# A change to a kernel

A Trainium2 kernel in raw Bass. Each change is traced through the code before it is run; then its result is given, and at the end why.

## The inputs

The reference program's inputs, by name, type and shape:

~~~text
x: float32 [32, 128, 128]
condB_deltat: float32 [32]
itok_B_0_6: int32 [32]
L0_cond_amplitudes: float32 [64]
L0_cond_frequencies: float32 [64]
L0_ffn_weight: float32 [128, 128]
L0_ffn_aux_weight1: float32 [128, 128]
L0_ffn_aux_weight2: float32 [128, 128]
L0_ffn_bias: float32 [128]
L1_cond_down_w: float32 [8, 128, 128]
L1_cond_down_b: float32 [8, 128]
L1_cond_up_w: float32 [8, 128, 128]
L1_cond_up_b: float32 [8, 128]
L1_cond_ln_g: float32 [8, 128]
L1_cond_ln_b: float32 [8, 128]
L1_ffn_Wr: float32 [8, 128]
L1_ffn_br: float32 [8]
L1_ffn_W1: float32 [8, 512, 128]
L1_ffn_b1: float32 [8, 512]
L1_ffn_W2: float32 [8, 128, 512]
L1_ffn_b2: float32 [8, 128]
~~~

## The kernel

This version passes the check below. Parts that the changes do not touch are left out, as marked.

~~~python
from contextlib import ExitStack
import concourse.bass as bass
from concourse import mybir
P = 128
BATCHES = 32
TOKENS = BATCHES * P
EXPERTS = 8
PROFILES = 8
FF = 512
CHUNKS = FF // P
GB = 4
GROUPS = BATCHES // GB
GN = GB * P
PART = 2 * GB
PITCH = TOKENS + P
# ... lines 16 to 21 stand in the diff
ID = 2 * P
NO_TOKEN = float(1 << 20)
CW = 260
# ... lines 25 to 35 left out
SP, PE, DVE = mybir.EngineType.SP, mybir.EngineType.PE, mybir.EngineType.DVE
ROUND = 1.5 * 2.0 ** 23
def adaln_moe(nc, xT, w0, bias0, waves, prof, cond, wr, br, w1, w2, b2, out):
    rows_d = nc.dram_tensor("expert_rows", (DUMMY + P, ROW), F32).ap()
    out_rows = out.rearrange("b s d -> (b s) d")
    with ExitStack() as ctx:
        def sb(name, shape, dt=F32):
            return ctx.enter_context(nc.sbuf_tensor(name, shape, dt))
        def sem(name):
            return ctx.enter_context(nc.semaphore(name))
# ... lines 46 to 57 left out
        ident = sb("ident", [P, P])
        swap = sb("swap", [P, P])
        before = sb("before", [P, P], BF16)
# ... lines 61 to 69 left out
        ang, turns, red, cosr, sin_t, cos_t, amp_t = (trig[:, i, :] for i in range(7))
        cs = sb("cs", [P, 2, BATCHES])
        rot_c = sb("rot_c", [P, 2, GB, P])
        rot = sb("rot", [P, 2, GB, P])
# ... lines 74 to 81 left out
        stats = sb("stats", [P, 2, GB, 6])
# ... lines 83 to 89 left out
        first = sb("first", [P, GB])
# ... lines 91 to 94 left out
        slot = sb("slot", [P, BATCHES], I32)
# ... lines 96 to 105 left out
        pastw = sb("pastw", [1, TILES, EXPERTS])
        tsum = sb("tsum", [1, TILES])
        esum = sb("esum", [1, TILES])
        pad_row = sb("pad_row", [1, EXPERTS], I32)
        tile_e = sb("tile_e", [1, TILES], I32)
        tile_r = sb("tile_r", [1, TILES], I32)
        rows = sb("rows", [P, 3, ROW])
        ids = sb("ids", [P, 6], I32)
        zero_i = sb("zero_i", [P, 1], I32)
        tileT = sb("tileT", [P, 3, P])
# ... lines 116 to 134 stand in the diff
        d_small = sem("d_small")
        d_x = [sem(f"d_x{g}") for g in range(GROUPS)]
        d_cond = [sem(f"d_cond{g}") for g in range(GROUPS)]
        d_experts = sem("d_experts")
        d_scatter = sem("d_scatter")
        d_late = sem("d_late")
# ... lines 141 to 147 stand in the diff
        s_wp = sem("s_wp")
        s_wpc = sem("s_wpc")
        s_chain = sem("s_chain")
        s_red = sem("s_red")
        s_amp = sem("s_amp")
        s_cs = sem("s_cs")
# ... lines 154 to 159 stand in the diff
        s_h = sem("s_h")
        s_tanh = sem("s_tanh")
        s_x1T = sem("s_x1T")
# ... lines 163 to 165 left out
        s_zc = sem("s_zc")
        s_y = sem("s_y")
        s_yc = sem("s_yc")
# ... lines 169 to 173 left out
        s_yhat = sem("s_yhat")
        s_nT = sem("s_nT")
        s_nTc = sem("s_nTc")
        s_nr = sem("s_nr")
        s_nrc = sem("s_nrc")
# ... lines 179 to 189 left out
        s_tiles = sem("s_tiles")
# ... lines 191 to 196 left out
        s_hloc = sem("s_hloc")
        s_hhic = sem("s_hhic")
        s_out = sem("s_out")
        s_res = sem("s_res")
        s_taken = sem("s_taken")
        s_resid = sem("s_resid")
        PICKS = 5
        N_CONST = 18
        N_ALL = N_CONST + 1
        block = ctx.enter_context(nc.Block(no_gpsimd_drain=True))
        def loaded(engine, table, first, high, n=3):
            at = slice(first, first + n) if isinstance(first, int) else bass.ds(first, n)
            return nc.values_load_multi_w_load_instructions(
                table[0:1, at], engines=(engine,), min_val=0, max_val=high,
# ... lines 211 to 221 stand in the diff
            sp.dma_start(prof_s[:, :], prof.rearrange("(a n) -> a n", a=1)).then_inc(d_prof, 16)
            sp.dma_start(x1T[:, 0, :], xT[:, 0:GN]).then_inc(d_x[0], 16)
            sp.dma_start(x1T[:, 1, :], xT[:, GN:2 * GN]).then_inc(d_x[1], 16)
            sp.wait_ge(d_prof, 16)
            for g in range(GROUPS):
                profiles = nc.values_load_multi_w_load_instructions(
                    prof_s[0:1, g * GB:(g + 1) * GB], engines=(SP,), min_val=0, max_val=PROFILES - 1)[1]
                for b, p in enumerate(profiles, g * GB):
# ... lines 230 to 233 left out
            sp.dma_start(w1_s[:, :, 0:EB], w1).then_inc(d_experts, 16)
            sp.dma_start(w1_s[:, :, EB:EW], b2.partition_broadcast(P)).then_inc(d_experts, 16)
            sp.dma_start(w2_s[:, :, :, :], w2).then_inc(d_experts, 16)
            def load_rows(k, r):
                sp.dma_start(rows[:, k, :], rows_d[bass.ds(r, P), :]).then_inc(d_rows[k], 16)
            sp.wait_ge(s_tiles, 1)
            starts = loaded(SP, tile_r, 0, DUMMY)
            sp.wait_ge(d_scatter, 16 * SOONER * GB)
            for t in range(3):
                load_rows(t, starts[t])
            def slot_free(tiles_done):
                sp.wait_ge(s_tT, tiles_done)
                sp.wait_ge(s_taken, tiles_done)
                sp.wait_ge(s_resid, tiles_done)
# ... lines 248 to 266 left out
            sp.wait_ge(s_tiles, 2)
            sp.wait_ge(d_late, 16 * (BATCHES - SOONER * GB))
# ... lines 269 to 272 left out
        def _(pool):
# ... lines 274 to 287 left out
            def amplitudes(part):
                at = slice(part * PART, (part + 1) * PART)
                pool.tensor_tensor(amp_t[:, at], amp_s.broadcast_to((P, PART)), delta_s[:, at], ALU.pow)\
                    .then_inc(s_amp, 1)
            def cos_part(g):
                pool.wait_ge(s_cs, 2 * (g * GB // PART + 1))
                if g >= 2:
                    pool.wait_ge(s_rot, GB * (g - 1))
                pool.tensor_tensor(rot_c[:, g % 2, :, :], ident[:, :].unsqueeze(1).broadcast_to((P, GB, P)),
                                   cs[:, 0, g * GB:(g + 1) * GB].unsqueeze(2).broadcast_to((P, GB, P)),
                                   ALU.mult).then_inc(s_rotc, 1)
# ... lines 299 to 302 left out
            def routing_constants():
                pool.affine_select(out=before[:, :], in_=before[:, :], compare_op=ALU.is_gt, fill=0.0, base=0,
                                   pattern=[[1, P]], channel_multiplier=-1).then_inc(s_const, 1)
                pool.memset(pad[:, ID:ID + 1].bitcast(I32), int(NO_TOKEN)).then_inc(s_const, 1)
                pool.iota(falling[:, :, :], pattern=[[0, GB], [-1, EXPERTS]], base=EXPERTS, channel_multiplier=0,
                          allow_small_or_imprecise_dtypes=True).then_inc(s_const, 1)
                pool.iota(area[:, :], pattern=[[PITCH, EXPERTS]], base=0, channel_multiplier=0,
                          allow_small_or_imprecise_dtypes=True).then_inc(s_const, 1)
                pool.iota(tau[:, :], pattern=[[1, TILES]], base=0, channel_multiplier=0,
                          allow_small_or_imprecise_dtypes=True).then_inc(s_const, 1)
                pool.iota(tau128[:, :], pattern=[[P, TILES]], base=0, channel_multiplier=0,
                          allow_small_or_imprecise_dtypes=True).then_inc(s_const, 1)
                pool.memset(payload[:, :, ID:ROW], 0.0).then_inc(s_const, 1)
                pool.memset(ones_8[:, :], 1.0).then_inc(s_const, 1)
                pool.memset(zero_i[:, :], 0).then_inc(s_const, 1)
                pool.wait_ge(s_const, N_CONST)
                pool.iota(payload[:, :, ID].bitcast(I32), pattern=[[P, BATCHES]], base=0, channel_multiplier=1)\
                    .then_inc(s_const, 1)
                pool.dma_start(rows_d[DUMMY:DUMMY + P, :], pad[:, :]).then_inc(d_dummy, 16)
            def add_x(g):
                pool.wait_ge(s_tanh, g + 1)
                pool.wait_ge(s_u, g + 1)
                pool.tensor_tensor(x1T[:, g, :], x1T[:, g, :], tanh_s[:, g % 2, :], ALU.add).then_inc(s_x1T, 1)
            def deviation(g):
                pool.wait_ge(s_var, g + 1)
                pool.tensor_tensor(rstd[:, g % 2, :], vareps[:, g % 2, :], neg_half[:, :], ALU.pow)\
                    .then_inc(s_rstd, 1)
            def scatter(g, batches=range(GB)):
                pool.wait_ge(s_slot, g + 1)
                pool.wait_ge(s_nrc, g + 1)
                pool.wait_ge(s_x1c, g + 1)
                pool.wait_ge(s_const, N_ALL)
                for b in (g * GB + i for i in batches):
                    pool.indirect_dma_start(
                        out=rows_d, out_offset=bass.IndirectOffsetOnAxis(ap=slot[:, b:b + 1], axis=0),
                        in_=payload[:, b, :], in_offset=None)\
                        .then_inc(d_scatter if g < SOONER else d_late, 16)
            last_token = pool.to_reg(TOKENS - 1)
            def take_ids(k, i, arrivals):
                pool.wait_ge(d_rows[k], arrivals)
                pool.tensor_tensor(ids[:, i:i + 1], rows[:, k, ID:ID + 1].bitcast(I32), zero_i[:, :], ALU.add)\
                    .then_inc(s_taken, 1)
            def store(k, i):
                pool.indirect_dma_start(
# ... lines 347 to 391 stand in the diff
            act.wait_ge(s_const, 6)
            nc.scalar.activation(warm[:, 0:1], neg_half[:, 0:1], ACT.Sin)
            act.dma_start(bias0_s[:, :], bias0.rearrange("(p a) -> p a", a=1)).then_inc(d_small, 16)
            act.dma_start(wr_s[:, :], wr).then_inc(d_small, 16)
            act.dma_start(br_s[:, :], br.partition_broadcast(P)).then_inc(d_small, 16)
            act.wait_ge(s_t1, 1)
            nc.scalar.activation(t1[:, :], ps_u[:, 0:P], ACT.Copy).then_inc(s_t1c, 1)
            act.wait_ge(s_wp, 1)
            nc.scalar.activation(wp[:, :], ps_h[:, 0:P], ACT.Copy).then_inc(s_wpc, 1)
            act.wait_ge(s_chain, 6)
# ... lines 402 to 407 stand in the diff
                    act.wait_ge(s_h, g - 1)
                nc.scalar.activation(u[:, g % 2, :], ps_u[:, :], ACT.Copy).then_inc(s_uc, 1)
            def tanh(g):
                act.wait_ge(s_h, g + 1)
                if g >= 2:
                    act.wait_ge(s_x1T, g - 1)
                nc.scalar.activation(tanh_s[:, g % 2, :], ps_h[:, :], ACT.Tanh, bias=bias0_s[:, 0:1])\
                    .then_inc(s_tanh, 1)
            def copy_x1(g):
                act.wait_ge(s_x1, g + 1)
                nc.scalar.activation(payload[:, g * GB:(g + 1) * GB, P:2 * P],
                                     ps_x1[:, :].rearrange("p (b d) -> p b d", b=GB), ACT.Copy).then_inc(s_x1c, 1)
            def relu_z(g):
                act.wait_ge(s_z, g + 1)
                if g >= 2:
                    act.wait_ge(s_y, g - 1)
                for b in range(g * GB, g * GB + GB):
                    op = nc.scalar.activation(zT[:, g % 2, cols(b)], ps_z[:, cols(b)], ACT.Relu,
                                              bias=cond_s[:, b, 2 * P:2 * P + 1])
                op.then_inc(s_zc, 1)
            def gain(g):
                act.wait_ge(s_nT, g + 1)
                if g >= 2:
                    act.wait_ge(s_log, g - 1)
                for b in range(g * GB, g * GB + GB):
                    op = nc.scalar.activation(xnT[:, g % 2, cols(b)], ps_n[:, cols(b)], ACT.Identity,
                                              scale=cond_s[:, b, 2 * P + 2:2 * P + 3],
                                              bias=cond_s[:, b, 2 * P + 3:2 * P + 4])
                op.then_inc(s_nTc, 1)
            def copy_xn(g):
                act.wait_ge(s_nr, g + 1)
                nc.scalar.activation(payload[:, g * GB:(g + 1) * GB, 0:P],
                                     ps_nr[:, :].rearrange("p (b d) -> p b d", b=GB), ACT.Copy).then_inc(s_nrc, 1)
            def copy_tile(k, tiles_done):
                act.wait_ge(s_tT, tiles_done)
                nc.scalar.activation(tileT[:, k, :], ps_t[:, k * P:(k + 1) * P], ACT.Copy).then_inc(s_tTc, 1)
            def relu_lo(k, tiles_done):
                act.wait_ge(s_hlo, tiles_done)
                for c in range(CHUNKS // 2):
                    op = nc.scalar.activation(hT[:, k, c * P:(c + 1) * P], ps_lo[:, c * P:(c + 1) * P],
# ... lines 448 to 465 stand in the diff
            relu_lo((TILES - 1) % 3, TILES)
        @block.tensor
        def _(pe):
            def keep_clock(bank_free, n):
                for _ in range(n):
                    nc.tensor.matmul(bank_free[:, 0:P], ones_b[:, :], ones_b[:, :], start=True, stop=True)
            pe.wait_ge(s_const, 6)
            keep_clock(ps_z, 24)
# ... lines 474 to 477 left out
            nc.tensor.matmul(ps_h[:, 0:P], w0_s[:, 0, :], t1[:, :], start=True, stop=True).then_inc(s_wp, 1)
            keep_clock(ps_z, 6)
            pe.wait_ge(s_wpc, 1)
            pe.wait_ge(s_const, 9)
            def mul_w(g):
# ... lines 483 to 491 left out
            def rotate(g):
                pe.wait_ge(s_uc, g + 1)
                pe.wait_ge(s_rot, GB * (g + 1))
                if g >= 1:
                    pe.wait_ge(s_tanh, g)
                for i in range(GB):
                    op = nc.tensor.matmul(ps_h[:, i * P:(i + 1) * P], u[:, g % 2, i * P:(i + 1) * P],
                                          rot[:, g % 2, i, :], start=True, stop=True)
                op.then_inc(s_h, 1)
            def turn_x1(g):
                pe.wait_ge(s_x1T, g + 1)
                if g >= 1:
                    pe.wait_ge(s_x1c, g)
                pe.wait_ge(s_uc, min(g + 2, GROUPS))
                for i in range(GB):
                    op = nc.tensor.transpose(ps_x1[:, i * P:(i + 1) * P], x1T[:, g, i * P:(i + 1) * P], ident[:, :])
                op.then_inc(s_x1, 1)
            def down(g):
                pe.wait_ge(d_cond[g], 16 * GB)
# ... lines 511 to 518 stand in the diff
                op.then_inc(s_z, 1)
            def up(g):
                pe.wait_ge(s_zc, g + 1)
                if g >= 1:
                    pe.wait_ge(s_yc, GB * g)
                for b in range(g * GB, g * GB + GB):
                    op = nc.tensor.matmul(ps_y[:, cols(b)], cond_s[:, b, P:2 * P], zT[:, g % 2, cols(b)],
                                          start=True, stop=True)
                op.then_inc(s_y, 1)
            def turn_y(g):
                pe.wait_ge(s_yc, GB * (g + 1))
                if g >= 2:
                    pe.wait_ge(s_yhat, g - 1)
                for i in range(GB):
                    op = nc.tensor.transpose(ps_yr[g % 2][:, i * P:(i + 1) * P], yT[:, g % 2, i * P:(i + 1) * P],
                                             ident[:, :])
                op.then_inc(s_yr, 1)
# ... lines 536 to 542 stand in the diff
                op.then_inc(s_nT, 1)
            def route(g):
                pe.wait_ge(s_nTc, g + 1)
                if g >= 1:
                    pe.wait_ge(s_slot, g)
                for i in range(GB):
# ... lines 549 to 557 stand in the diff
                op.then_inc(s_nr, 1)
            def prefix(g):
                pe.wait_ge(s_onehot, g + 1)
                pe.wait_ge(s_const, N_CONST)
# ... lines 562 to 574 left out
                if g in (SOONER - 1, GROUPS - 1):
                    pe.wait_ge(s_seen, g + 2)
                    op = nc.tensor.matmul(ps_cnt, ones_b[:, :], seen[:, (g + 1) % 2, :], start=True, stop=True,
                                          skip_group_check=True)
                op.then_inc(s_pre, 1)
# ... lines 580 to 585 stand in the diff
                for half, used, done in ((ps_lo, s_hloc, s_hlo), (ps_hi, s_hhic, s_hhi)):
                    if read is not None:
                        pe.wait_ge(used, read)
                    for c in range(CHUNKS // 2) if half is ps_lo else range(CHUNKS // 2, CHUNKS):
                        op = nc.tensor.matmul(half[:, c * P:(c + 1) * P], stage[:, k, c * P:(c + 1) * P],
                                              tileT[:, k, :], start=True, stop=True)
                    op.then_inc(done, 1)
            def output(k, e, tiles_ready, freed=None):
                pe.wait_ge(s_hloc, tiles_ready)
                pe.wait_ge(s_hhic, tiles_ready)
                if freed is not None:
                    pe.wait_ge(s_res, freed)
                for c in range(CHUNKS):
                    w2_e = w2_s[:, bass.ds(e, 1), c, :].rearrange("p a d -> p (a d)")
                    op = nc.tensor.matmul(ps_out[k][:, 0:P], hT[:, k, c * P:(c + 1) * P], w2_e,
# ... lines 601 to 637 stand in the diff
                        hidden((k + 1) % 3, j * 3 + (k + 2), j * 3 + (k + 1))
                        turn_tile((k + 2) % 3, j * 16 + (16 if k == 0 else 32))
# ... lines 640 to 646 stand in the diff
            hidden((TILES - 2) % 3, TILES - 1, TILES - 2)
            turn_tile((TILES - 1) % 3, 16 * (TILES // 3))
            output((TILES - 3) % 3, expert[0], TILES - 2, TILES - 5)
            hidden((TILES - 1) % 3, TILES, TILES - 1)
            output((TILES - 2) % 3, expert[1], TILES - 1, TILES - 4)
            output((TILES - 1) % 3, expert[2], TILES, TILES - 3)
        @block.vector
        def _(dve):
# ... lines 655 to 666 left out
            nc.vector.scalar_tensor_tensor(out=red, in0=turns, scalar=-TWO_PI_C, in1=ang,
                                           op0=ALU.mult, op1=ALU.add).then_inc(s_red, 1)
# ... lines 669 to 671 left out
            nc.vector.tensor_scalar(turns, red, -1.0, None, ALU.mult).then_inc(s_red, 1)
            dve.wait_ge(s_red, 3)
            nc.vector.tensor_tensor(ang, red, turns, ALU.max).then_inc(s_red, 1)
            dve.wait_ge(s_red, 4)
            nc.vector.tensor_scalar(cosr, ang, -1.0, 1.5707963267948966, ALU.mult, ALU.add).then_inc(s_chain, 1)
            dve.wait_ge(s_sin, 2)
            def tables(part):
                dve.wait_ge(s_amp, part + 1)
                for row, wave in enumerate((cos_t, sin_t)):
                    at = slice(part * PART, (part + 1) * PART)
                    nc.vector.tensor_tensor(cs[:, row, at], wave[:, at], amp_t[:, at], ALU.mult).then_inc(s_cs, 1)
            def build_rot(g, i):
# ... lines 684 to 691 stand in the diff
                b = g * GB + i
                nc.vector.scalar_tensor_tensor(out=rot[:, g % 2, i, :], in0=swap[:, :],
                                               scalar=cs[:, 1, b:b + 1], in1=rot_c[:, g % 2, i, :],
                                               op0=ALU.mult, op1=ALU.add).then_inc(s_rot, 1)
            def add_y(g, i):
# ... lines 697 to 702 left out
                nc.vector.scalar_tensor_tensor(out=yT[:, g % 2, cols(b)], in0=ps_y[:, cols(b)],
                                               scalar=cond_s[:, b, 2 * P + 1:2 * P + 2],
                                               in1=x1T[:, g, cols(b)], op0=ALU.add, op1=ALU.add).then_inc(s_yc, 1)
            def moments(g):
# ... lines 707 to 714 left out
            def add_eps(g):
                dve.wait_ge(s_mv, g + 1)
                nc.vector.tensor_scalar(vareps[:, g % 2, :], mv[:, g % 2, :, 1], EPS, None, ALU.add)\
                    .then_inc(s_var, 1)
            def normalise(g):
# ... lines 720 to 727 left out
                op.then_inc(s_yhat, 1)
            def wide(t):
                return t.unsqueeze(2).broadcast_to((P, GB, EXPERTS))
            def pick(g, part):
                if part == 0:
# ... lines 733 to 735 left out
                    nc.vector.tensor_tensor(logits[:, :, :], ps_log.rearrange("p (b e) -> p b e", b=GB),
                                            br_s[:, :].unsqueeze(1).broadcast_to((P, GB, EXPERTS)),
                                            ALU.add).then_inc(s_pick, 1)
# ... lines 739 to 754 left out
            def count(g, part):
# ... lines 756 to 763 left out
            def find_slot(g, part):
# ... lines 765 to 801 left out
            def sooner_tiles(part):
# ... lines 803 to 830 left out
                elif part == 6:
# ... lines 832 to 835 left out
                    nc.vector.tensor_tensor(tile_r[:, 0:SOON], tsum[:, 0:SOON], tau128[:, 0:SOON], ALU.add)\
                        .then_inc(s_tiles, 1)
            def later_tiles(part):
# ... lines 839 to 859 left out
                elif part == 8:
                    nc.vector.tensor_scalar(tile_r[:, SOON:TILES], tsum[:, 0:LATER], float(DUMMY), None, ALU.min)\
                        .then_inc(s_tiles, 1)
# ... lines 863 to 867 left out
            def stage_expert(k, e):
                nc.vector.tensor_scalar(stage[:, k, :], w1_s[:, bass.ds(e, 1), :].rearrange("p a f -> p (a f)"),
                                        1.0, None, ALU.mult).then_inc(s_stage, 1)
            def residual(k, arrivals, staged, freed=None):
                dve.wait_ge(d_rows[k], arrivals)
                dve.wait_ge(s_stage, staged)
                if freed is not None:
                    dve.wait_ge(s_res, freed)
                nc.vector.tensor_tensor(resid[:, k, :], rows[:, k, P:2 * P], stage[:, k, EB:EW], ALU.add)\
                    .then_inc(s_resid, 1)
            def relu_hi(k, tiles_done):
                dve.wait_ge(s_hhi, tiles_done)
                for c in range(CHUNKS // 2, CHUNKS):
# ... lines 881 to 931 stand in the diff
                between(0)
                if e is not None:
                    dve.wait_ge(s_hloc, t + 1)
                    dve.wait_ge(s_hhic, t + 1)
                    dve.wait_ge(s_resid, t + 1)
# ... lines 937 to 943 stand in the diff
            tables(0)
            dve.wait_ge(s_cs, 2)
            dve.wait_ge(s_const, 9)
            for i in range(GB):
                op = nc.vector.tensor_scalar(rot_c[:, 0, i, :], ident[:, :], cs[:, 0, i:i + 1], None, ALU.mult)
            op.then_inc(s_rotc0, 1)
            for i in range(GB):
# ... lines 951 to 998 stand in the diff
    from concourse import mybir as _mybir
    from concourse.bass_utils import run_bass_kernel_spmd as _run
    a = {k: np.asarray(v) for k, v in inputs.items()}
# ... lines 1002 to 1029 left out
~~~

## The check

Each version is built for the chip and then run in the instruction-level simulator with its race detector on. The run must end, and the outputs must be finite and agree with the reference within bounds. A version can fail by a data race, a semaphore race, a deadlock, NaN or inf, wrong values, a read of memory that it has not written, or a refusal by the build. The simulator fills memory that was never written with NaN and refuses most reads of bytes that still belong to an earlier tile. The race detector takes semaphore waits and drains, with what follows from them, as order. Queue order serves between TensorE's matmuls and transposes, except in the row-tile case below; on another engine it does not order a compute instruction's write after an earlier compute instruction's read, whatever the distance. It also counts as data races, when nothing orders them, two engines on one PSUM bank and 32-partition quadrant, reads included; two matmuls from different row tiles of one tiling mode into one bank and quadrant; and two Pool instructions in which different Q7 cores both read or both write the same 16 partitions, the cores being counted from each operand's start partition. A wait on an engine's compute instruction covers its earlier compute instructions. Most reads of SBUF or PSUM bytes last written under another tensor's name are refused, padding included.

## Change 1, to the kernel above

~~~diff
--- before.py
+++ after.py
@@ -16,6 +16,8 @@
 DUMMY = EXPERTS * PITCH
 TILES = TOKENS // P + EXPERTS - 1
 SOONER = 4
+OVERLAPPED = 5
+ACT_COS = 5
 SOON = SOONER * GB - EXPERTS + 1
 LATER = TILES - SOON
 ROW = 260
@@ -116,19 +118,19 @@
         stage = sb("stage", [P, 3, EW])
         hT = sb("hT", [P, 3, FF])
         resid = sb("resid", [P, 3, P])
-        res = sb("res", [P, 3, P])
+        res = sb("res", [P, 6, P])
         bank = [ctx.enter_context(nc.psum_tensor(f"bank{i}", [P, GN], F32)) for i in range(8)]
         ps_u, ps_h, ps_z, ps_y, ps_r = bank[0], bank[1], bank[2], bank[3], bank[7]
         ps_yr = (bank[4], bank[6])
         ps_n = bank[5]
-        ps_nr = ps_z
+        ps_nr = ps_n
         ps_x1 = ps_u
         ps_log = ps_r[:, 0:GB * EXPERTS]
         ps_pre = ps_r[:, 64:64 + GB * EXPERTS]
         ps_cnt = ps_r[:, 128:128 + EXPERTS]
-        ps_t = bank[3]
+        ps_t = bank[2]
         ps_lo, ps_hi = bank[0], bank[1]
-        ps_out = (bank[4], bank[6], bank[5])
+        ps_out = (bank[3], bank[4], bank[6])
         d_w0 = sem("d_w0")
         d_trig = sem("d_trig")
         d_prof = sem("d_prof")
@@ -141,7 +143,7 @@
         d_pads = sem("d_pads")
         d_dummy = sem("d_dummy")
         d_rows = [sem(f"d_rows{k}") for k in range(3)]
-        d_res = [sem(f"d_res{k}") for k in range(3)]
+        d_res = [sem(f"d_res{k}") for k in range(6)]
         s_const = sem("s_const")
         s_t1 = sem("s_t1")
         s_t1c = sem("s_t1c")
@@ -154,6 +156,7 @@
         s_sin = sem("s_sin")
         s_rotc0 = sem("s_rotc0")
         s_rotc = sem("s_rotc")
+        s_rotca = sem("s_rotca")
         s_rot = sem("s_rot")
         s_u = sem("s_u")
         s_uc = sem("s_uc")
@@ -211,11 +214,14 @@
                 skip_runtime_bounds_check_because="the table's values are in this range as they are made")[1]
         def cols(b):
             return slice(b % GB * P, b % GB * P + P)
-        def in_turn(lags):
-            for t in range(min(lags.values()), GROUPS + max(lags.values())):
-                for stage_name, lag in lags.items():
-                    if 0 <= t - lag < GROUPS:
-                        yield stage_name, t - lag
+        def in_turn(lags, tile_steps=()):
+            turns = [(g + lag, order, stage_name, g) for order, (stage_name, lag) in enumerate(lags.items())
+                     for g in range(GROUPS)]
+            turns += [(when, len(lags) + order, stage_name, t)
+                      for order, (stage_name, first, every, n) in enumerate(tile_steps)
+                      for t, when in ((t, first + every * t) for t in range(n))]
+            for _, _, stage_name, g in sorted(turns):
+                yield stage_name, g
         @block.sync
         def _(sp):
             sp.dma_start(waves_s[:, :], waves).then_inc(d_trig, 16)
@@ -347,45 +353,45 @@
                     out=out_rows, out_offset=bass.IndirectOffsetOnAxis(ap=ids[:, i:i + 1], axis=0),
                     in_=res[:, k, :], in_offset=None, bounds_check=last_token, oob_is_err=False)\
                     .then_inc(d_res[k], 16)
-            for stage_name, g in in_turn({"dev": 3, "cos": -2, "add": 0, "scatter": 5}):
-                if (stage_name, g) == ("scatter", GROUPS - 3):
-                    for t in range(3):
-                        take_ids(t, t, 16)
-                if stage_name == "cos" and g < 2 or stage_name == "scatter" and g > GROUPS - 3:
-                    continue
-                {"cos": cos_part, "add": add_x, "dev": deviation, "scatter": scatter}[stage_name](g)
-                if (stage_name, g) in (("add", 0), ("add", 1)):
-                    amplitudes(g + 2)
-                if (stage_name, g) == ("add", 2):
-                    routing_constants()
             def result_ready(t):
                 pool.wait_ge(s_res, t + 1)
                 pool.wait_ge(s_taken, t + 1)
-            take_ids(0, 3, 32)
-            scatter(GROUPS - 2, (0, 1))
-            result_ready(0)
-            store(0, 0)
-            scatter(GROUPS - 2, (2, 3))
-            take_ids(1, 4, 32)
-            result_ready(1)
-            store(1, 1)
-            take_ids(2, 5, 32)
-            scatter(GROUPS - 1)
-            result_ready(2)
-            store(2, 2)
-            with pool.Fori(0, (TILES - 6) // 6) as j:
+            def take_and_store(t):
+                take_ids((t + 3) % 3, (t + 3) % 6, 16 * ((t + 3) // 3 + 1))
+                result_ready(t)
+                store(t % 6, t % 6)
+            for stage_name, g in in_turn({"cos": -1.2, "add": 0.68, "dev": 1.82, "scatter0": 3.52, "scatter1": 3.96,
+                                          "scatter2": 4.13, "scatter3": 4.3},
+                                         (("take", 8.2, 0.01, 3), ("store", 9.15, 0.33, OVERLAPPED))):
+                if stage_name == "cos" and 2 <= g < ACT_COS:
+                    cos_part(g)
+                if stage_name == "add":
+                    add_x(g)
+                    if g < 2:
+                        amplitudes(g + 2)
+                    if g == 2:
+                        routing_constants()
+                if stage_name == "dev":
+                    deviation(g)
+                if stage_name.startswith("scatter"):
+                    scatter(g, (int(stage_name[-1]),))
+                if stage_name == "take":
+                    take_ids(g, g, 16)
+                if stage_name == "store":
+                    take_and_store(g)
+            for t in range(OVERLAPPED, 6):
+                take_and_store(t)
+            with pool.Fori(1, 6) as j:
                 for q in range(6):
-                    pool.wait_ge(s_res, j * 6 + (q + 4))
-                    pool.wait_ge(s_taken, j * 6 + (q + 6))
-                    take_ids(q % 3, q, j * 32 + 16 * (q // 3 + 3))
-                    store(q % 3, (q + 3) % 6)
-            for t in range(6 + (TILES - 6) // 6 * 6, TILES + 3):
-                result_ready(t - 3)
-                if t < TILES:
-                    take_ids(t % 3, t % 6, 16 * (t // 3 + 1))
-                store((t - 3) % 3, (t - 3) % 6)
-            for k in range(3):
-                pool.wait_ge(d_res[k], 16 * (TILES // 3))
+                    take_ids(q % 3, (q + 3) % 6, j * 32 + 16 * (q // 3 + 2))
+                    pool.wait_ge(s_res, j * 6 + (q + 1))
+                    pool.wait_ge(s_taken, j * 6 + (q + 1))
+                    store(q, q)
+            for t in range(36, TILES):
+                result_ready(t)
+                store(t % 6, t % 6)
+            for k in range(6):
+                pool.wait_ge(d_res[k], 16 * ((TILES - 1 - k) // 6 + 1))
         @block.scalar
         def _(act):
             act.dma_start(w0_s[:, :, :], w0).then_inc(d_w0, 16)
@@ -402,6 +408,13 @@
             nc.scalar.activation(sin_t, red, ACT.Sin).then_inc(s_sin, 1)
             nc.scalar.activation(cos_t, cosr, ACT.Sin).then_inc(s_sin, 1)
             nc.scalar.activation(warm[:, 1:2], cosr[:, 0:1], ACT.Tanh)
+            def cos_part(g):
+                act.wait_ge(s_cs, 2 * (g * GB // PART + 1))
+                act.wait_ge(s_rot, GB * (g - 1))
+                for i in range(GB):
+                    op = nc.scalar.activation(rot_c[:, g % 2, i, :], ident[:, :], ACT.Copy,
+                                              scale=cs[:, 0, g * GB + i:g * GB + i + 1])
+                op.then_inc(s_rotca, 1)
             def copy_u(g):
                 act.wait_ge(s_u, g + 1)
                 if g >= 2:
@@ -448,18 +461,28 @@
                                               ACT.Relu, bias=stage[:, k, FF + c:FF + c + 1])
                 op.then_inc(s_hloc, 1)
             act.wait_ge(d_small, 48)
-            for stage_name, g in in_turn({"u": 0, "gain": 4, "z": 1, "tanh": 0, "x1": 1, "xn": 4}):
-                if (stage_name, g) == ("xn", GROUPS - 2):
-                    copy_tile(0, 1)
-                    relu_lo(0, 1)
-                    copy_tile(1, 2)
-                if (stage_name, g) == ("xn", GROUPS - 1):
-                    relu_lo(1, 2)
-                    copy_tile(2, 3)
+            for stage_name, g in in_turn({"cos": -1.2, "u": 0.13, "tanh": 0.39, "gain": 2.4, "x1": 1.6, "xn": 2.7, "z": 0.96},
+                                         (("copy", 8.2, 0.33, OVERLAPPED + 1), ("relu", 8.51, 0.33, OVERLAPPED))):
+                if stage_name == "cos" and g >= ACT_COS:
+                    cos_part(g)
+                if stage_name == "u":
+                    copy_u(g)
+                if stage_name == "tanh":
+                    tanh(g)
+                if stage_name == "gain":
+                    gain(g)
+                if stage_name == "x1":
+                    copy_x1(g)
+                if stage_name == "xn":
+                    copy_xn(g)
                 if stage_name == "z":
                     act.wait_ge(d_cond[g], 16 * GB)
-                {"u": copy_u, "tanh": tanh, "x1": copy_x1, "z": relu_z, "gain": gain, "xn": copy_xn}[stage_name](g)
-            with act.Fori(0, TILES // 3 - 1) as j:
+                    relu_z(g)
+                if stage_name == "copy":
+                    copy_tile(g % 3, g + 1)
+                if stage_name == "relu":
+                    relu_lo(g % 3, g + 1)
+            with act.Fori(1, TILES // 3 - 1) as j:
                 for k in range(3):
                     relu_lo((k + 2) % 3, j * 3 + (k + 3))
                     copy_tile(k, j * 3 + (k + 4))
@@ -511,8 +534,6 @@
                 pe.wait_ge(s_x1T, g + 1)
                 if g >= 1:
                     pe.wait_ge(s_zc, g)
-                if g >= 4:
-                    pe.wait_ge(s_nrc, g - 3)
                 for b in range(g * GB, g * GB + GB):
                     op = nc.tensor.matmul(ps_z[:, cols(b)], cond_s[:, b, 0:P], x1T[:, g, cols(b)],
                                           start=True, stop=True)
@@ -536,7 +557,7 @@
             def turn_yhat(g):
                 pe.wait_ge(s_yhat, g + 1)
                 if g >= 1:
-                    pe.wait_ge(s_nTc, g)
+                    pe.wait_ge(s_nrc, g)
                 for i in range(GB):
                     op = nc.tensor.transpose(ps_n[:, i * P:(i + 1) * P], yhat[:, g % 2, i * P:(i + 1) * P],
                                              ident[:, :])
@@ -549,9 +570,6 @@
                     op = nc.tensor.matmul(ps_log[:, i * EXPERTS:(i + 1) * EXPERTS],
                                           xnT[:, g % 2, i * P:(i + 1) * P], wr_s[:, :], start=True, stop=True)
                 op.then_inc(s_log, 1)
-                pe.wait_ge(s_zc, min(g + 4, GROUPS))
-                if g >= 1:
-                    pe.wait_ge(s_nrc, g)
                 for i in range(GB):
                     op = nc.tensor.transpose(ps_nr[:, i * P:(i + 1) * P], xnT[:, g % 2, i * P:(i + 1) * P],
                                              ident[:, :])
@@ -580,6 +598,10 @@
             def turn_tile(k, arrivals):
                 pe.wait_ge(d_rows[k], arrivals)
                 nc.tensor.transpose(ps_t[:, k * P:(k + 1) * P], rows[:, k, 0:P], ident[:, :]).then_inc(s_tT, 1)
+            def first_tile():
+                pe.wait_ge(s_tiles, 1)
+                pe.wait_ge(s_zc, GROUPS)
+                turn_tile(0, 16)
             def hidden(k, tiles_ready, read=None):
                 pe.wait_ge(s_stage, tiles_ready)
                 pe.wait_ge(s_tTc, tiles_ready)
@@ -601,37 +623,48 @@
                                           start=(c == 0), stop=(c == CHUNKS - 1))
                 op.then_inc(s_out, 1)
             pe.wait_ge(d_small, 48)
-            idle = {("prefix", GROUPS - 4): ps_h, ("route", GROUPS - 3): ps_h, ("nT", GROUPS - 3): ps_h,
-                    ("route", GROUPS - 2): ps_h, ("nT", GROUPS - 2): ps_h, ("prefix", GROUPS - 2): ps_out[1],
-                    ("route", GROUPS - 1): ps_out[1]}
-            steps = {"u": mul_w, "up": up, "h": rotate, "prefix": prefix, "yr": turn_y, "x1": turn_x1, "z": down,
-                     "nT": turn_yhat, "route": route}
-            for stage_name, g in in_turn({"up": 2, "u": 0, "nT": 4, "z": 1, "prefix": 5, "h": 0, "x1": 1, "yr": 2,
-                                          "route": 4}):
-                if (stage_name, g) in idle:
-                    keep_clock(idle[stage_name, g], 12)
-                if (stage_name, g) == ("prefix", GROUPS - 3):
-                    pe.wait_ge(s_tiles, 1)
+            def tile_step(t):
+                if t == 0:
+                    pe.wait_ge(d_experts, 48)
                     pe.wait_ge(s_x1c, GROUPS)
-                    turn_tile(0, 16)
-                if (stage_name, g) == ("route", GROUPS - 2):
-                    expert = loaded(PE, tile_e, 0, EXPERTS - 1)
-                    pe.wait_ge(d_experts, 48)
-                    hidden(0, 1)
-                    turn_tile(1, 16)
-                if (stage_name, g) == ("route", GROUPS - 1):
-                    hidden(1, 2, 1)
-                    turn_tile(2, 16)
-                    output(0, expert[0], 1)
-                if (stage_name, g) != ("prefix", GROUPS - 1):
-                    steps[stage_name](g)
-            hidden(2, 3, 2)
-            turn_tile(0, 32)
-            output(1, expert[1], 2)
-            prefix(GROUPS - 1)
-            hidden(0, 4, 3)
-            turn_tile(1, 32)
-            output(2, expert[2], 3)
+                hidden(t % 3, t + 1, t if t else None)
+                turn_tile((t + 1) % 3, 16 * ((t + 1) // 3 + 1))
+                if t % 3 == 1:
+                    experts[:] = loaded(PE, tile_e, t - 1, EXPERTS - 1)
+                if t == 1:
+                    pe.wait_ge(s_yc, GB * GROUPS)
+                if t == 3:
+                    pe.wait_ge(s_yhat, GROUPS)
+                if t:
+                    output((t - 1) % 3, experts[(t - 1) % 3], t, t - 3 if t > 3 else None)
+            experts = [None] * 3
+            for stage_name, g in in_turn({"up": 1.14, "u": 0, "nT": 2.28, "z": 0.9, "prefix": 3.1, "h": 0.26, "x1": 1.5,
+                                          "yr": 1.55, "route": 2.56},
+                                         (("turn", 8.16, 1, 1), ("tile", 8.45, 0.33, OVERLAPPED))):
+                if stage_name == "up":
+                    up(g)
+                if stage_name == "u":
+                    mul_w(g)
+                if stage_name == "nT":
+                    turn_yhat(g)
+                if stage_name == "z":
+                    down(g)
+                if stage_name == "prefix":
+                    prefix(g)
+                if stage_name == "h":
+                    rotate(g)
+                if stage_name == "x1":
+                    turn_x1(g)
+                if stage_name == "yr":
+                    turn_y(g)
+                if stage_name == "route":
+                    route(g)
+                if stage_name == "turn":
+                    first_tile()
+                if stage_name == "tile":
+                    tile_step(g)
+            for t in range(OVERLAPPED, 7):
+                tile_step(t)
             def tiles_between(first, last):
                 with pe.Fori(first, last) as j:
                     for k in range(3):
@@ -640,7 +673,7 @@
                         if k == 0:
                             expert = loaded(PE, tile_e, j * 3, EXPERTS - 1)
                         output(k, expert[k], j * 3 + (k + 1), j * 3 + (k - 2))
-            tiles_between(1, SOON // 3)
+            tiles_between(2, SOON // 3)
             pe.wait_ge(s_experts, 1)
             tiles_between(SOON // 3, TILES // 3 - 1)
             expert = loaded(PE, tile_e, TILES - 3, EXPERTS - 1)
@@ -684,8 +717,10 @@
                 if i == 0:
                     if g == 0:
                         dve.wait_ge(s_rotc0, 1)
+                    elif g < ACT_COS:
+                        dve.wait_ge(s_rotc, g)
                     else:
-                        dve.wait_ge(s_rotc, g)
+                        dve.wait_ge(s_rotca, g - ACT_COS + 1)
                     dve.wait_ge(s_cs, 2 * (g * GB // PART + 1))
                     if g >= 2:
                         dve.wait_ge(s_h, g - 1)
@@ -881,51 +916,12 @@
                     op = nc.vector.tensor_scalar(hT[:, k, c * P:(c + 1) * P], ps_hi[:, c * P:(c + 1) * P],
                                                  stage[:, k, FF + c:FF + c + 1], 0.0, ALU.add, ALU.max)
                 op.then_inc(s_hhic, 1)
-            def front_step(t, between=lambda part: None):
-                routed, added, built, normed = t - 5, t - 2, t + 1, t - 3
-                routing, adding = 0 <= routed < GROUPS, 0 <= added < GROUPS
-                building, norming = 0 <= built < GROUPS, 0 <= normed < GROUPS
-                if norming:
-                    moments(normed)
-                if routing:
-                    if routed == 0:
-                        dve.wait_ge(s_const, N_CONST)
-                        dve.wait_ge(d_small, 48)
-                    pick(routed, 0)
-                if norming:
-                    add_eps(normed)
-                for part in range(1, 6):
-                    if routing:
-                        pick(routed, part)
-                    between(part - 1)
-                    if adding and part < 5:
-                        add_y(added, part - 1)
-                if t in (1, 2):
-                    tables(t + 1)
-                if building:
-                    build_rot(built, 0)
-                if routing:
-                    count(routed, 0)
-                between(5)
-                if building:
-                    build_rot(built, 1)
-                if routing:
-                    count(routed, 1)
-                between(6)
-                if building:
-                    build_rot(built, 2)
-                    build_rot(built, 3)
-                if routing and routed < GROUPS - 2:
-                    for part in range(3):
-                        find_slot(routed, part)
-                if norming:
-                    normalise(normed)
             def result(k, tiles_done, stored=None):
                 dve.wait_ge(s_out, tiles_done)
                 dve.wait_ge(s_resid, tiles_done)
                 if stored is not None:
                     dve.wait_ge(d_res[k], stored)
-                nc.vector.tensor_tensor(res[:, k, :], ps_out[k][:, 0:P], resid[:, k, :], ALU.add)\
+                nc.vector.tensor_tensor(res[:, k, :], ps_out[k % 3][:, 0:P], resid[:, k % 3, :], ALU.add)\
                     .then_inc(s_res, 1)
             def step(t, e, between=lambda i: None):
                 relu_hi(t % 3, t + 1)
@@ -937,7 +933,7 @@
                     stage_expert(t % 3, e)
                 between(1)
                 if t >= 1:
-                    result((t - 1) % 3, t, 16 * ((t - 1) // 3) if t > 3 else None)
+                    result((t - 1) % 6, t, 16 * ((t - 1) // 6) if t > 6 else None)
                 between(2)
                 if t + 1 < TILES:
                     residual((t + 1) % 3, 16 * ((t + 1) // 3 + 1), t + 2, t - 1 if t >= 2 else None)
@@ -951,48 +947,72 @@
                 build_rot(0, i)
             nc.vector.memset(seen[:, 0, :], 0.0).then_inc(s_seen, 1)
             tables(1)
-            for t in range(SOONER + 5):
-                front_step(t)
-            front_step(SOONER + 5, sooner_tiles)
-            dve.wait_ge(s_tiles, 1)
-            dve.wait_ge(d_experts, 48)
-            expert = loaded(DVE, tile_e, 0, EXPERTS - 1)
-            front_step(SOONER + 6, lambda part: stage_expert(part, expert[part]) if part < 3 else None)
-            expert = loaded(DVE, tile_e, 3, EXPERTS - 1)
-            residual(0, 16, 1)
-            step(0, expert[0])
-            front_step(GROUPS + 3)
-            for part in range(3):
-                find_slot(GROUPS - 2, part)
-            step(1, expert[1])
-            front_step(GROUPS + 4)
-            step(2, expert[2])
-            for part in range(3):
-                find_slot(GROUPS - 1, part)
+            expert = [None] * 6
+            lags = {"norm": 2.09, "add0": 1.28, "slot0": 3.3, "add1": 1.34, "slot1": 3.36, "add2": 1.4, "slot2": 3.42,
+                    "add3": 1.46, "stats": 1.56, "eps": 1.73, "pick0": 2.73, "rot0": -0.25, "pick1": 2.78,
+                    "rot1": -0.2, "pick2": 2.83, "rot2": -0.15, "pick3": 2.88, "rot3": -0.1, "pick4": 2.93,
+                    "pick5": 2.98, "count0": 3.03, "count1": 3.06}
+            for stage_name, g in in_turn(lags, (("soon", 6.52, 0.085, 7), ("stage", 7.7, 0.12, 3), ("resid", 8.47, 1, 1),
+                                                ("step", 8.66, 0.33, OVERLAPPED))):
+                if stage_name == "norm":
+                    normalise(g)
+                if stage_name.startswith("add"):
+                    add_y(g, int(stage_name[-1]))
+                if stage_name.startswith("slot"):
+                    find_slot(g, int(stage_name[-1]))
+                if stage_name == "stats":
+                    moments(g)
+                if stage_name == "eps":
+                    add_eps(g)
+                if stage_name == "pick0" and g == 0:
+                    dve.wait_ge(s_const, N_CONST)
+                    dve.wait_ge(d_small, 48)
+                if stage_name.startswith("pick"):
+                    pick(g, int(stage_name[-1]))
+                if stage_name == "rot0" and g in (2, 3):
+                    tables(g)
+                if stage_name.startswith("rot") and g:
+                    build_rot(g, int(stage_name[-1]))
+                if stage_name.startswith("count"):
+                    count(g, int(stage_name[-1]))
+                if stage_name == "soon":
+                    sooner_tiles(g)
+                if stage_name == "stage":
+                    if g == 0:
+                        dve.wait_ge(s_tiles, 1)
+                        dve.wait_ge(d_experts, 48)
+                        expert[:] = loaded(DVE, tile_e, 0, EXPERTS - 1, 6)
+                    stage_expert(g, expert[g])
+                if stage_name == "resid":
+                    residual(0, 16, 1)
+                if stage_name == "step":
+                    if g == 3:
+                        expert[:] = loaded(DVE, tile_e, 6, EXPERTS - 1) * 2
+                    step(g, expert[(g + 3) % 6])
             nc.vector.tensor_tensor(pad_row[:, :], ps_cnt[0:1, :], area[0:1, :], ALU.add).then_inc(s_padrow, 1)
-            for part in range(4):
+            for part in range(5):
                 later_tiles(part)
-            expert = loaded(DVE, tile_e, 6, EXPERTS - 1)
-            step(3, expert[0], lambda i: later_tiles(4 + i))
-            step(4, expert[1], lambda i: later_tiles(7 + i) if i < 2 else None)
-            step(5, expert[2], lambda i: later_tiles(9 + i) if i < 2 else None)
+            step(5, expert[2], lambda i: later_tiles(5 + i))
+            for part in range(8, 11):
+                later_tiles(part)
             dve.wait_ge(s_experts, 1)
             step(6, loaded(DVE, tile_e, 9, EXPERTS - 1)[0])
-            with dve.Fori(2, TILES // 3 - 2) as j:
-                for k in range(3):
-                    relu_hi((k + 1) % 3, j * 3 + (k + 2))
-                    if k == 0:
-                        expert = loaded(DVE, tile_e, j * 3 + 4, EXPERTS - 1)
-                    dve.wait_ge(s_hloc, j * 3 + (k + 2))
-                    dve.wait_ge(s_hhic, j * 3 + (k + 2))
-                    dve.wait_ge(s_resid, j * 3 + (k + 2))
-                    stage_expert((k + 1) % 3, expert[k])
-                    result(k, j * 3 + (k + 1), j * 16)
-                    residual((k + 2) % 3, j * 16 + (16 if k == 0 else 32), j * 3 + (k + 3), j * 3 + k)
-            last = loaded(DVE, tile_e, TILES - 3, EXPERTS - 1)[1:]
-            for t in range(TILES - 5, TILES):
-                step(t, last[t - TILES + 5] if t < TILES - 3 else None)
-            result((TILES - 1) % 3, TILES, 16 * ((TILES - 1) // 3))
+            with dve.Fori(1, 5) as j:
+                for k in range(6):
+                    relu_hi((k + 1) % 3, j * 6 + (k + 2))
+                    if k % 3 == 0:
+                        expert = loaded(DVE, tile_e, j * 6 + (k + 4), EXPERTS - 1)
+                    dve.wait_ge(s_hloc, j * 6 + (k + 2))
+                    dve.wait_ge(s_hhic, j * 6 + (k + 2))
+                    dve.wait_ge(s_resid, j * 6 + (k + 2))
+                    stage_expert((k + 1) % 3, expert[k % 3])
+                    result(k, j * 6 + (k + 1), j * 16)
+                    residual((k + 2) % 3, j * 32 + 16 * ((k + 2) // 3 + 1), j * 6 + (k + 3), j * 6 + k)
+            for t in range(31, TILES):
+                if t in (31, 34):
+                    last = loaded(DVE, tile_e, t + 3, EXPERTS - 1, min(3, TILES - t - 3))
+                step(t, last[(t - 31) % 3] if t < TILES - 3 else None)
+            result((TILES - 1) % 6, TILES, 16 * ((TILES - 1) // 6))
 def kernel(**inputs):
     import numpy as np
     import concourse.bacc as _bacc
~~~

### Trace

1. The diff in order.
- Constants OVERLAPPED=5 and ACT_COS=5.
- `res` grows from 3 to 6 slots, and `d_res` likewise. `ids` stays at 6 columns.
- PSUM: `ps_nr` moves from bank 2 to bank 5, `ps_t` to bank 2, `ps_out` to banks 3, 4 and 6.
- New `s_rotca`. `in_turn` takes fractional lags and tile steps.
- Pool: `take_and_store`, `Fori(1, 6)`, a tail over 36..38, final waits on six `d_res`.
- ACT: `cos_part` for groups 5..7, copy and relu for the first tiles.
- PE: `down` loses its `s_nrc` wait, `turn_yhat` waits `s_nrc`, `route` loses two waits; `first_tile` and `tile_step` are added; loops start at 2.
- DVE: `front_step` is replaced by lags; `result` uses k % 3 for PSUM and resid; loops run in sixes.

2. Constants: GROUPS=8, TILES=39, SOON=9, LATER=30. `res` grows by 3 x 128 x 4 = 1536 bytes per partition, which is small. Eight banks remain eight.

3. Bank 5 now holds both ps_n and ps_nr. Does `route(g)` overwrite what `gain(g)` reads? It waits `s_nTc >= g+1`, which follows gain. `turn_yhat(g)` waits `s_nrc >= g`, which follows `copy_xn(g-1)`. Both directions close. xnT[g%2] is rewritten by gain(g) after s_nT g+1; that transpose waited s_nrc g, so route(g-2) and its transposes are over.

4. Bank 2: `first_tile` waits `s_zc >= 8`, and down(7) at 7.9 precedes 8.16. Bank 0: tile_step(0) waits `s_x1c >= 8`. Bank 1: the last tanh precedes x1T(7), which precedes s_x1 and s_x1c, so it is covered. Bank 3: output(0) at t=1 waits `s_yc >= 32`. Bank 4: output(1) at t=2 (9.11) follows nT(6) at 8.28, which waited s_yhat 7; group 6 was the last in bank 4. Bank 6: t=3 waits s_yhat 8. All close.

5. PE counts. t=1 loads experts 0..2, used at t=1,2,3 for tiles 0,1,2; t=4 loads 3..5, used at t=4,5,6. Loop j=2, k=0: hidden is tile 7, turn is tile 8 with 48 arrivals, output is tile 6 with freed 4. All agree with tile_step(6), which turned tile 7. tile_step(4) outputs tile 3 with freed 1, correct.

6. DVE counts. step(0) stages index 3, step(3) stages tile 6 from the new list, step(5) tile 8, step(6) tile 9. Loop j=1, k=0: relu tile 7, stage tile 10 from index 10, result tile 6 into slot 0 waiting d_res[0] >= 16. j=4, k=5: relu tile 30. The tail loads 34..36 at t=31 and 37..38 at t=34. The last result is slot 2 waiting 96, six earlier stores (2,8,..,32). Counts close.

7. ACT: copies 0..5 and relus 0..4 precede the loop; j=1, k=0 does relu of tile 5 and copy of tile 6. `s_rotca` counts 1..3 for groups 5..7 and is awaited so. Pool: j=1, q=0 takes tile 9 at 64 arrivals, which is 16*(9//3+1). j=5 ends with tile 38 and store 35; then 36..38. No deadlock shows: store(4) at 10.47 waits s_res 5 from step(5), which needs prefix(7) and find_slot(7), but no Pool scatter(7).

8. Does `ids` keep its order? Tile T uses column T%6, read by `store(t % 6, t % 6)` through `IndirectOffsetOnAxis(ap=ids[...])`. In `take_and_store(3)`, `take_ids(0, 0, 48)` writes column 0 for tile 6 before `result_ready(3)`. store(0) read column 0 earlier. In the old code the wait `s_res >= j*6 + (q+4)` came first: for tile 6, s_res >= 4 means result(3) is done, and result(3) had waited `d_res[0] >= 16`, so store(0) was complete.

9. What orders store(0) before take 6 now? Result of tile t waits only for store t-6. The latest result known before take 6 is tile 2 (`s_res >= 3`), which waits for no store, since `stored` is None for t <= 6 in step. So `d_res` gives nothing.

10. The other chain is the arrival. Tile 6 goes into rows slot 0 after `slot_free(4)`: s_tT >= 4, s_taken >= 4, s_resid >= 4 (the calling lines are left out; slot reuse needs tiles 0..3). The fourth s_taken is take 3, which Pool issues before store(0). Pool's own waits on s_taken reach 3. So nothing covers the store.

11. Does the Pool queue close it? The check takes semaphore waits and drains, with what follows from them, as order; Pool's queue order does not put take 6's write after store(0)'s earlier read. The Trainium skill's DMA page says the dependable ordering for DMAs is the completion semaphore. Nothing here waits on d_res for this pair. The middle trip repeats it: j=2, q=0 takes tile 15 into column 3, read by store(9), while result(11) vouches only for store(5).

12. Bank 7: `soon` part 0 stands at 6.52, after find_slot(3) part 2 at 6.42. route(4) at PE 6.56 waits `s_slot >= 4` and `s_nTc >= 5`, then writes ps_log in bank 7. yr(5) before it waits s_yc 24, add_y at 6.46, also before 6.52. Formerly sooner_tiles(0) followed pick(4,0), which consumed the logits. If an early part reads ps_cnt, DVE and PE meet on one bank and quadrant; those lines are left out, so this remains possible only. The PSUM page warns that disjoint columns of one bank still collide.

13. Weighing: the counts, banks and expert indices are consistent. The ids overwrite follows on every schedule from printed waits, subject only to the omitted slot_free calls, and the bank 7 overlap is a second candidate of the same class. Either would be reported before wrong values. The forecast is a data race.

Verdict before the run: it fails with a data race (chance of passing: 15 in 100).

### Result

The version deadlocked.

~~~text
DeadlockException: Deadlock detected!
simulate(): machine quiescent with 27 timeline(s) still parked — deadlock:
  core 0 I-1342: parked on SemWait { wait: SyncWait { sync_type: semaphore, id: 185, ant_name: Some("s_hlo"), wait_mode: sem_ge_imm, wait_value: Some(1), wait_reg: None }, receive_overhead_ns: 8 }
  core 0 I-1935: parked on SemWait { wait: SyncWait { sync_type: semaphore, id: 154, ant_name: Some("s_x1c"), wait_mode: sem_ge_imm, wait_value: Some(8), wait_reg: None }, receive_overhead_ns: 12 }
  core 0 I-3181: parked on SemWait { wait: SyncWait { sync_type: semaphore, id: 159, ant_name: Some("s_yr"), wait_mode: sem_ge_imm, wait_value: Some(8), wait_reg: None }, receive_overhead_ns: 7 }
[cut]
~~~

## Trying a fix

`tile_step(0)` stands at 8.45 in the tensor order and waits `s_x1c` >= 8. `turn_x1(7)`, which must come first, stands at 7 + 1.5 = 8.5, so the queue waits on its own later work. On the scalar engine, `relu_lo(0, 1)` at 8.51 waits `s_hlo` >= 1 ahead of `copy_x1(7)` at 8.6: a second cycle. `s_yr` >= 8 is likely `moments(7)` waiting behind them. The new lags set this off. Bank 0 needs the `s_x1c` wait, so both x1 steps must move ahead: 1.44 and 1.5 cross only tile steps.

Steps 8 to 11 name a separate fault, hidden so far: `take_ids` rewrites a column that `store` three tiles back may still read. Before each reuse, Pool must wait for that store's `d_res`.

~~~diff
--- before.py
+++ after.py
@@ -358,4 +358,6 @@
                 pool.wait_ge(s_taken, t + 1)
             def take_and_store(t):
+                if t >= 3:
+                    pool.wait_ge(d_res[(t + 3) % 6], 16 * ((t + 3) // 6))
                 take_ids((t + 3) % 3, (t + 3) % 6, 16 * ((t + 3) // 3 + 1))
                 result_ready(t)
@@ -384,4 +386,5 @@
             with pool.Fori(1, 6) as j:
                 for q in range(6):
+                    pool.wait_ge(d_res[(q + 3) % 6], j * 16 + 16 * ((q + 3) // 6))
                     take_ids(q % 3, (q + 3) % 6, j * 32 + 16 * (q // 3 + 2))
                     pool.wait_ge(s_res, j * 6 + (q + 1))
@@ -462,5 +465,5 @@
                 op.then_inc(s_hloc, 1)
             act.wait_ge(d_small, 48)
-            for stage_name, g in in_turn({"cos": -1.2, "u": 0.13, "tanh": 0.39, "gain": 2.4, "x1": 1.6, "xn": 2.7, "z": 0.96},
+            for stage_name, g in in_turn({"cos": -1.2, "u": 0.13, "tanh": 0.39, "gain": 2.4, "x1": 1.5, "xn": 2.7, "z": 0.96},
                                          (("copy", 8.2, 0.33, OVERLAPPED + 1), ("relu", 8.51, 0.33, OVERLAPPED))):
                 if stage_name == "cos" and g >= ACT_COS:
@@ -639,5 +642,5 @@
                     output((t - 1) % 3, experts[(t - 1) % 3], t, t - 3 if t > 3 else None)
             experts = [None] * 3
-            for stage_name, g in in_turn({"up": 1.14, "u": 0, "nT": 2.28, "z": 0.9, "prefix": 3.1, "h": 0.26, "x1": 1.5,
+            for stage_name, g in in_turn({"up": 1.14, "u": 0, "nT": 2.28, "z": 0.9, "prefix": 3.1, "h": 0.26, "x1": 1.44,
                                           "yr": 1.55, "route": 2.56},
                                          (("turn", 8.16, 1, 1), ("tile", 8.45, 0.33, OVERLAPPED))):
~~~

Tensor runs `turn_x1(7)` at 8.44 before 8.45, and scalar runs `copy_x1(7)` at 8.5 before 8.51, so both cycles open; the later tile steps then find their producers earlier in each order. The `d_res` waits count only stores already issued: tile 6 waits 16 on slot 0, tile 12 waits 32. The main risk is step 12's bank 7 overlap between `sooner_tiles` and `route(4)`, which rests on left-out lines and could appear next. Chance of passing: 57 in 100.

The patched version passed the check.

The run confirms that moving both x1 steps ends the deadlock; the patched version was not run on a chip. The patch cures the fault. "must move ahead" is too strong: the tile, copy and relu steps could have moved later instead. The `d_res` waits were not tested alone, so the pass proves neither their need nor the race. The try states that fault as settled, but it rests in part on the left-out `slot_free` calls. The added waits give up overlap between a take and the store that last used its column.

## Why change 1 failed

The deciding rule comes from the code: each engine's stream holds its waits in program order, so a wait placed in a stream ahead of that stream's own work that its increment needs, directly or through another engine, is never met, on any timing.

Before the change the whole-number lags kept this order: group 7's x1 steps fell in turn 8 on both engines, and the wait for `s_x1c` >= 8 on the tensor engine and the first relu on the scalar engine in turn 10.

A chip would hang too (not run): the Trainium skill's debugging page names an unsatisfiable set of semaphore waits as a cause of hangs.

The trace in hindsight. Step 4 took the bank 0 wait as protection and never asked whether it could be met. It compared positions for `down(7)` but not for `turn_x1(7)`. Step 7 wrote "No deadlock shows" after tracing only the Pool's late stores, and did not compare `copy_x1(7)` with the first relu on ACT.

Steps 8 to 11 found a missing `d_res` order before `take_ids` rewrites a column of `ids`. The message does not report it, so no run shows it as a failure. The patched version adds that order in `take_and_store` and in the Pool loop. Step 12's bank 7 order is unchanged in the patched version, which passed the check; that does not support the suspicion, and settles nothing about a chip. Step 13 ranked a race first although the hang holds on every schedule.

To carry over. When a static interleave is reordered, compare on each engine the queue position of every wait with that of the work that its increment needs, and follow that work through the other engines; here the last group's steps met the first tile's. A wait that closes a race must also be one that can be met.
